# Entry stage: the start value of the output rows (bias plus gathered node features) is built by DMA fills and accumulating gathers instead of a Vector add

A Trainium2 kernel in raw Bass, reviewed for correctness before it was run.

## The reference

~~~python
import numpy as np
import jax
import jax.numpy as jnp
def _softmax(x, axis=-1):
    return jax.nn.softmax(x, axis=axis)
def _gelu(x):
    return jax.nn.gelu(x, approximate=True)
def _silu(x):
    return jax.nn.silu(x)
def _sigmoid(x):
    return jax.nn.sigmoid(x)
def _layernorm(x, axis=-1, eps=1e-05):
    m = jnp.mean(x, axis=axis, keepdims=True)
    v = jnp.var(x, axis=axis, keepdims=True)
    return (x - m) / jnp.sqrt(v + eps)
def _scatter_add(tgt, idx, src, axis=0):
    return tgt.at[idx].add(src)
def _segment_sum(src, seg, n):
    return jax.ops.segment_sum(src, seg, n)
kernel_name = 'mk_gnn_resnorm_d4_gnn_r32_118aaa'
def setup_inputs(seed: int=0):
    np.random.seed(seed)
    _w = jnp.asarray
    def _rec_inputs():
        import jax
        import jax.numpy as jnp
        _gk = jax.random.key(seed)
        x = -0.0001006 + 1 * jax.random.normal(jax.random.fold_in(_gk, 1), (50000, 96), jnp.float32)
        src = jax.random.randint(jax.random.fold_in(_gk, 2), (50000,), 0, 50000, jnp.int32)
        dst = jax.random.randint(jax.random.fold_in(_gk, 3), (50000,), 0, 50000, jnp.int32)
        _o = jnp.argsort(dst, stable=True)
        src = src[_o]
        dst = dst[_o]
        edge_attr_32 = 0.000196303 + 1.00016 * jax.random.normal(jax.random.fold_in(_gk, 12), (50000, 32), jnp.float32)
        return (x, src, dst, edge_attr_32)
    x, src, dst, edge_attr_32 = _rec_inputs()
    def _L0_gnn_setup():
        import jax, jax.numpy as jnp
        import numpy as np
        N_NODES = 50000
        N_EDGES = 25000
        D_FEAT = 96
        OUT_DIM = 96
        key = jax.random.key(seed)
        k1, k2, k3, k4 = jax.random.split(key, 4)
        x = jax.random.normal(k1, (N_NODES, D_FEAT), dtype=jnp.float32)
        W = jax.random.normal(k2, (D_FEAT, OUT_DIM), dtype=jnp.float32) / np.sqrt(D_FEAT)
        b = jnp.zeros((OUT_DIM,), dtype=jnp.float32)
        src = jax.random.randint(k3, (N_EDGES,), 0, N_NODES, dtype=jnp.int64)
        dst = jax.random.randint(k4, (N_EDGES,), 0, N_NODES, dtype=jnp.int64)
        return {'x': x, 'W': W, 'b': b, 'src': src, 'dst': dst}
    _L0_gnn_all = _L0_gnn_setup()
    _L0_gnn_in = {k: v for k, v in _L0_gnn_all.items() if k in ('W', 'b')}
    del _L0_gnn_all
    def _L1_gnn_setup():
        import jax, jax.numpy as jnp
        import numpy as np
        N, E = (50000, 25000)
        DIN = DOUT = 96
        DE = 32
        def _egnn_conv(x, src, dst, edge_attr, W_msg, W_edge, W_root, b):
            msg = x[src] @ W_msg + edge_attr @ W_edge
            agg = jax.ops.segment_max(msg, dst, num_segments=x.shape[0])
            agg = jnp.where(jnp.isneginf(agg), 0.0, agg)
            return agg + x @ W_root + b
        key = jax.random.key(seed)
        ks = jax.random.split(key, 10)
        rn = lambda k, sh, sc: jax.random.normal(k, sh, jnp.float32) * sc
        return {'X': rn(ks[0], (N, DIN), 1.0), 'edge_index': jax.random.randint(ks[1], (2, E), 0, N, jnp.int32), 'edge_attr': rn(ks[2], (E, DE), 1.0), 'W1_msg': rn(ks[3], (DIN, DOUT), DIN ** (-0.5)), 'W1_edge': rn(ks[4], (DE, DOUT), DE ** (-0.5)), 'W1_root': rn(ks[5], (DIN, DOUT), DIN ** (-0.5)), 'b1': jnp.zeros((DOUT,), jnp.float32), 'W2_msg': rn(ks[6], (DOUT, DOUT), DOUT ** (-0.5)), 'W2_edge': rn(ks[7], (DE, DOUT), DE ** (-0.5)), 'W2_root': rn(ks[8], (DOUT, DOUT), DOUT ** (-0.5)), 'b2': jnp.zeros((DOUT,), jnp.float32)}
    _L1_gnn_all = _L1_gnn_setup()
    _L1_gnn_in = {k: v for k, v in _L1_gnn_all.items() if k in ('W1_msg', 'W1_edge', 'W1_root', 'b1', 'W2_msg', 'W2_edge', 'W2_root', 'b2')}
    del _L1_gnn_all
    def _L2_gnn_setup():
        import jax, jax.numpy as jnp
        import numpy as np
        EPS = 1e-07
        BETA = 1.0
        key = jax.random.key(seed)
        k1, k2, k3, k4 = jax.random.split(key, 4)
        N, E, D_IN, D_OUT = (50000, 25000, 96, 96)
        feat = jax.random.normal(k1, (N, D_IN), dtype=jnp.float32)
        src = jax.random.randint(k2, (E,), 0, N, dtype=jnp.int32)
        dst = jax.random.randint(k3, (E,), 0, N, dtype=jnp.int32)
        W = jax.random.normal(k4, (D_IN, D_OUT), dtype=jnp.float32) / np.sqrt(D_IN)
        b = jnp.zeros((D_OUT,), dtype=jnp.float32)
        return {'feat': feat, 'src': src, 'dst': dst, 'W': W, 'b': b}
    _L2_gnn_all = _L2_gnn_setup()
    _L2_gnn_in = {k: v for k, v in _L2_gnn_all.items() if k in ('W', 'b')}
    del _L2_gnn_all
    def _L3_gnn_setup():
        import jax, jax.numpy as jnp
        import numpy as np
        N_NODES = 50000
        N_EDGES = 25000
        D_IN = 96
        D_OUT = 96
        NEG_SLOPE = 0.2
        key = jax.random.key(seed)
        k1, k2, k3, k4, k5 = jax.random.split(key, 5)
        x = jax.random.normal(k1, (N_NODES, D_IN), dtype=jnp.float32)
        W = jax.random.normal(k2, (D_IN, D_OUT), dtype=jnp.float32) * (1.0 / np.sqrt(D_IN))
        att_src = jax.random.normal(k3, (D_OUT,), dtype=jnp.float32) * 0.1
        att_dst = jax.random.normal(k4, (D_OUT,), dtype=jnp.float32) * 0.1
        bias = jnp.zeros((D_OUT,), dtype=jnp.float32)
        edge_index = jax.random.randint(k5, (2, N_EDGES), 0, N_NODES, dtype=jnp.int64)
        return {'x': x, 'W': W, 'att_src': att_src, 'att_dst': att_dst, 'bias': bias, 'edge_index': edge_index}
    _L3_gnn_all = _L3_gnn_setup()
    _L3_gnn_in = {k: v for k, v in _L3_gnn_all.items() if k in ('W', 'att_src', 'att_dst', 'bias')}
    del _L3_gnn_all
    return {'x': x, 'src': src, 'dst': dst, 'edge_attr_32': edge_attr_32, 'L0_gnn_W': _L0_gnn_in['W'], 'L0_gnn_b': _L0_gnn_in['b'], 'L1_gnn_W1_msg': _L1_gnn_in['W1_msg'], 'L1_gnn_W1_edge': _L1_gnn_in['W1_edge'], 'L1_gnn_W1_root': _L1_gnn_in['W1_root'], 'L1_gnn_b1': _L1_gnn_in['b1'], 'L1_gnn_W2_msg': _L1_gnn_in['W2_msg'], 'L1_gnn_W2_edge': _L1_gnn_in['W2_edge'], 'L1_gnn_W2_root': _L1_gnn_in['W2_root'], 'L1_gnn_b2': _L1_gnn_in['b2'], 'L2_gnn_W': _L2_gnn_in['W'], 'L2_gnn_b': _L2_gnn_in['b'], 'L3_gnn_W': _L3_gnn_in['W'], 'L3_gnn_att_src': _L3_gnn_in['att_src'], 'L3_gnn_att_dst': _L3_gnn_in['att_dst'], 'L3_gnn_bias': _L3_gnn_in['bias']}
def reference(x, src, dst, edge_attr_32, L0_gnn_W, L0_gnn_b, L1_gnn_W1_msg, L1_gnn_W1_edge, L1_gnn_W1_root, L1_gnn_b1, L1_gnn_W2_msg, L1_gnn_W2_edge, L1_gnn_W2_root, L1_gnn_b2, L2_gnn_W, L2_gnn_b, L3_gnn_W, L3_gnn_att_src, L3_gnn_att_dst, L3_gnn_bias):
    import jax
    import jax.numpy as jnp
    def _L0_gnn_ref(x, W, b, src, dst):
        import jax, jax.numpy as jnp
        import numpy as np
        N_NODES = 50000
        N_EDGES = 25000
        D_FEAT = 96
        OUT_DIM = 96
        ones = jnp.ones(src.shape[0], dtype=x.dtype)
        deg_out = jax.ops.segment_sum(ones, src, num_segments=N_NODES)
        deg_in = jax.ops.segment_sum(ones, dst, num_segments=N_NODES)
        inv_sqrt_out = jnp.where(deg_out > 0, jax.lax.rsqrt(deg_out), 0.0)
        inv_sqrt_in = jnp.where(deg_in > 0, jax.lax.rsqrt(deg_in), 0.0)
        h = x @ W
        coef = inv_sqrt_out[src] * inv_sqrt_in[dst]
        msg = h[src] * coef[:, None]
        agg = jax.ops.segment_sum(msg, dst, num_segments=N_NODES)
        return agg + b
    def _L1_gnn_ref(X, edge_index, edge_attr, W1_msg, W1_edge, W1_root, b1, W2_msg, W2_edge, W2_root, b2):
        import jax, jax.numpy as jnp
        import numpy as np
        N, E = (50000, 25000)
        DIN = DOUT = 96
        DE = 32
        def _egnn_conv(x, src, dst, edge_attr, W_msg, W_edge, W_root, b):
            msg = x[src] @ W_msg + edge_attr @ W_edge
            agg = jax.ops.segment_max(msg, dst, num_segments=x.shape[0])
            agg = jnp.where(jnp.isneginf(agg), 0.0, agg)
            return agg + x @ W_root + b
        src, dst = (edge_index[0], edge_index[1])
        c1 = jax.nn.leaky_relu(_egnn_conv(X, src, dst, edge_attr, W1_msg, W1_edge, W1_root, b1))
        c2 = jax.nn.leaky_relu(_egnn_conv(c1, src, dst, edge_attr, W2_msg, W2_edge, W2_root, b2))
        return c2
    def _L2_gnn_ref(feat, src, dst, W, b):
        import jax, jax.numpy as jnp
        import numpy as np
        EPS = 1e-07
        BETA = 1.0
        N = feat.shape[0]
        m = jax.nn.relu(feat[src]) + EPS
        logits = BETA * m
        seg_max = jax.ops.segment_max(logits, dst, num_segments=N)
        ex = jnp.exp(logits - seg_max[dst])
        denom = jax.ops.segment_sum(ex, dst, num_segments=N)
        a = ex / denom[dst]
        msg = jax.ops.segment_sum(a * m, dst, num_segments=N)
        feats = feat + msg
        return feats @ W + b
    def _L3_gnn_ref(x, W, att_src, att_dst, bias, edge_index):
        import jax, jax.numpy as jnp
        import numpy as np
        N_NODES = 50000
        N_EDGES = 25000
        D_IN = 96
        D_OUT = 96
        NEG_SLOPE = 0.2
        N = x.shape[0]
        h = x @ W
        loops = jnp.arange(N, dtype=edge_index.dtype)
        src = jnp.concatenate([edge_index[0], loops])
        dst = jnp.concatenate([edge_index[1], loops])
        a_src = h @ att_src
        a_dst = h @ att_dst
        e = jax.nn.leaky_relu(a_src[src] + a_dst[dst], NEG_SLOPE)
        m = jax.ops.segment_max(e, dst, num_segments=N)
        e = jnp.exp(e - m[dst])
        denom = jax.ops.segment_sum(e, dst, num_segments=N)
        alpha = e / (denom[dst] + 1e-16)
        out = jax.ops.segment_sum(h[src] * alpha[:, None], dst, num_segments=N)
        return jnp.tanh(out + bias)
    edge_index = jnp.stack([src, dst])
    x = _layernorm(x + _L0_gnn_ref(x, L0_gnn_W, L0_gnn_b, src, dst), axis=-1)
    x = _layernorm(x + _L1_gnn_ref(x, edge_index, edge_attr_32, L1_gnn_W1_msg, L1_gnn_W1_edge, L1_gnn_W1_root, L1_gnn_b1, L1_gnn_W2_msg, L1_gnn_W2_edge, L1_gnn_W2_root, L1_gnn_b2), axis=-1)
    x = _layernorm(x + _L2_gnn_ref(x, src, dst, L2_gnn_W, L2_gnn_b), axis=-1)
    x = _layernorm(x + _L3_gnn_ref(x, L3_gnn_W, L3_gnn_att_src, L3_gnn_att_dst, L3_gnn_bias, edge_index), axis=-1)
    return x
_drawn_inputs = setup_inputs
def setup_inputs(seed=0):
    import zlib
    import numpy as np
    out = dict(_drawn_inputs(seed))
    spreads = {'L0_gnn_b': (0.0, 0.1),
     'L1_gnn_b1': (0.0, 0.1),
     'L1_gnn_b2': (0.0, 0.1),
     'L2_gnn_b': (0.0, 0.1),
     'L3_gnn_bias': (0.0, 0.1)}
    factors = {}
    for name, (base, spread) in spreads.items():
        noise = np.random.default_rng([zlib.crc32(name.encode()), seed]).standard_normal(out[name].shape)
        drawn = base * np.exp(spread * noise) if base else spread * noise
        out[name] = jnp.asarray(drawn.astype(out[name].dtype))
    for name, factor in factors.items():
        out[name] = (out[name] * factor).astype(out[name].dtype)
    return out
~~~

## The kernel before

This version passed the check below.

Parts that the change does not touch are left out, as marked.

~~~python
import numpy as np
import concourse.bass as bass
from concourse import mybir
from contextlib import ExitStack
F32 = mybir.dt.float32
I32 = mybir.dt.int32
F16 = mybir.dt.float16
ALU = mybir.AluOpType
ACT = mybir.ActivationFunctionType
D = 96
DE = 32
Q = 8
N_NODES = 50000
N_EDGES = 50000
K = 392
NP = 128 * K
EP = NP
NCH = K // Q
FIX = K
TR = EP + 128
YW = D + 2
COUNT, ROW = D, D + 1
BITS = 9
BIG = 1.0e38
FAR = 1 << 20
LN_EPS = 1e-5
MSG_EPS = 1e-7
LEAK = 0.01
LEAK_ATT = 0.2
assert N_NODES == N_EDGES and NCH * Q == K and K < 1 << BITS
class Kept:
    pass
class Stage(ExitStack):
# ... lines 34 to 36 left out
    def sem(self, name):
        self.sems.append(self.enter_context(self.nc.semaphore(name)))
        return self.sems[-1]
def tiles(c):
    return Q if c < NCH else 1
def cols(c):
    return slice(c * Q, c * Q + tiles(c))
def rows(table, c):
    if c < NCH:
        return table[0:EP, :].rearrange("(p k) d -> p k d", p=128)[:, c * Q:(c + 1) * Q, :]
    return table[EP:TR, :].rearrange("(p k) d -> p k d", k=1)
STARTS = [b * Q for b in range(NCH - 1)] + [K - 8, K - 4, K - 2, K, K + 1]
NL = len(STARTS) - 2
# ... lines 50 to 60 left out
def fours(c):
    return sum((width(i) + 3) // 4 for i in range(c))
class Landed:
    def __init__(self, k, name, slots):
# ... lines 65 to 70 left out
def entering(step):
    return range(NCH - 1, NL) if step == NCH - 1 else range(step, min(step + 1, NCH - 1))
def due(step, late):
    return [step] if 0 <= step < NL else [NL] if step == NL + late else []
def kept_in(s, slots):
    return sum(STARTS[c] // Q % slots == s for c in range(NL))
def rounds(n, s, of):
    return (n - s + of - 1) // of
# ... lines 79 to 115 left out
def segment_kernel(nc, x, src_k, dst_ext, dst_before, starts, edge_k, W0, b0, W1m, W1e, W1r, b1, W2m, W2e, W2r, b2,
                   Wg, bg, Wa, att, ba, out):
    ctx = ExitStack()
    with ctx:
        def sb(name, shape, dt=F32):
            return ctx.enter_context(nc.sbuf_tensor(name, shape, dt))
        def sem(name):
            return ctx.enter_context(nc.semaphore(name))
        dram = lambda name, shape: nc.dram_tensor(name, shape, F32).ap()
# ... lines 125 to 142 left out
        k.src = sb("src", [128, K], I32)
        k.nidx = sb("nidx", [128, K + 1], I32)
        k.dstf = sb("dstf", [128, K])
        k.next_same = sb("next_same", [128, K])
# ... lines 147 to 159 left out
        k.O = sb("O", [128, K + 1, D])
        entry(nc, k, first, x, dst_before, starts, xs, b0)
        layer0(nc, k, second, first, xs, h0, t1, r1, W0, W1m, W1r, b1)
        first.close()
# ... lines 164 to 171 left out
def numbering(nc, k, stage, src_k, dst_ext):
    EXACT = 3
    ctx = ExitStack()
    with ctx:
        def sb(name, shape, dt=F32):
            return ctx.enter_context(nc.sbuf_tensor("nu_" + name, shape, dt))
        def ps(name):
            return ctx.enter_context(nc.psum_tensor("nu_" + name, [128, 512], F32))
# ... lines 180 to 205 left out
        E = sb("E", [128, K])
        psC, psU, psO = ps("psC"), ps("psU"), ps("psO")
        table = nc.dram_tensor("nu_table", (NP + K, 1), F32).ap()
        windows_of = table[0:NP, :].rearrange("(p k) d -> p (k d)", p=128)
# ... lines 210 to 215 left out
        upto_ready = sem("upto_ready")
        tallied = sem("tallied")
        padded = sem("padded")
        start_known = sem("start_known")
# ... lines 220 to 237 left out
        def _(pool):
# ... lines 239 to 250 left out
            pool.wait_ge(zeroed, 2)
            pool.affine_select(out=k.before[:, :], in_=k.before[:, :], compare_op=ALU.is_gt, fill=0.0,
                               base=0, pattern=[[1, 128]], channel_multiplier=-1).then_inc(consts, 1)
            pool.affine_select(out=k.ident[:, :], in_=k.ident[:, :], compare_op=ALU.not_equal, fill=1.0,
                               base=0, pattern=[[-1, 128]], channel_multiplier=1).then_inc(consts, 1)
            pool.wait_ge(start_known, 1)
            pool.wait_ge(padded, 16)
            pool.wait_ge(in_table, 16)
            pool.indirect_dma_start(E[:, :], None, windows_of,
                                    bass.IndirectOffsetOnAxis(first_free[:, 0:1], 1)).then_inc(windows, 16)
        @block.vector
        def _(dve):
# ... lines 263 to 307 left out
            for c in range(NCH):
                if c >= 2:
                    dve.wait_ge(tallied, c - 1)
                for q in range(EXACT):
                    dve.tensor_scalar(hot_lo[:, c % 2, q, :], k.iota_lo[:, :],
                                      lo[:, c * Q + q:c * Q + q + 1], None, ALU.is_equal)
                dve.tensor_tensor(hot_hi[:, c % 2, :, :], k.iota_hi[:, :].unsqueeze(1).to_broadcast([128, Q, 128]),
                                  hi[:, cols(c)].unsqueeze(2).to_broadcast([128, Q, 128]), ALU.is_equal)\
                   .then_inc(hot_ready, 1)
                if c == 1:
                    amounts()
                if c % 5 == 4:
                    compress(c // 5)
            dve.wait_ge(tallied, NCH)
            dve.tensor_tensor_scan(summed[:, :], psC[:, 0:K], g[:, :], 0.0, ALU.add, ALU.max)
            dve.tensor_scalar(half_all[:, :], psU[:, K - 1:K], 0.5, None, ALU.mult)
            dve.drain()
# ... lines 325 to 338 left out
            dve.drain()
            dve.tensor_copy(k.nidx[:, 0:K], E[:, :])
            dve.tensor_copy(k.nidx[:, FIX:FIX + 1], k.dstf[:, 0:1])
        @block.scalar
        def _(act):
            act.wait_ge(consts, 7)
            act.wait_ge(keyed, 1)
            for c in range(NCH):
                if c >= 2:
                    act.wait_ge(tallied, c - 1)
                for q in range(EXACT, Q):
                    made = act.activation(hot_lo[:, c % 2, q, :], k.iota_lo[:, :], ACT.Sign,
                                          bias=from_lo[:, c * Q + q:c * Q + q + 1])
                made.then_inc(upto_ready, 1)
        @block.tensor
        def _(pe):
            pe.wait_ge(consts, 7)
            pe.wait_ge(totals, 1)
            pe.matmul(psO[:, 0:1], k.before[:, :], upto[:, K - 1:K], start=True, stop=True).then_inc(offsets, 1)
            for c in range(NCH):
                pe.wait_ge(hot_ready, c + 1)
                for q in range(EXACT):
                    pe.matmul(psC[:, 0:K], hot_hi[:, c % 2, q, :], hot_lo[:, c % 2, q, :],
                              start=c + q == 0, stop=c == NCH - 1 and q == EXACT - 1)
                pe.wait_ge(upto_ready, c + 1)
                for q in range(EXACT, Q):
                    done = pe.matmul(psU[:, 0:K], hot_hi[:, c % 2, q, :], hot_lo[:, c % 2, q, :],
                                     start=c == 0 and q == EXACT, stop=c == NCH - 1 and q == Q - 1)
                done.then_inc(tallied, 1)
            pe.wait_ge(row_sums, 1)
            pe.matmul(psO[:, 1:2], k.before[:, :], summed[:, K - 1:K], start=True, stop=True).then_inc(row_offs, 1)
def entry(nc, k, stage, x, dst_before, starts, xs, b0):
    RING = 8
    HOT = 4
    NHOT = K // HOT
    YRING = 4
    HELD_BACK = NCH - 7
    ctx = ExitStack()
    with ctx:
        def sb(name, shape, dt=F32):
            return ctx.enter_context(nc.sbuf_tensor("en_" + name, shape, dt))
        def ps(name, banks=1):
            return ctx.enter_context(nc.psum_tensor("en_" + name, [128, banks * 512], F32))
        def sem(name):
            return stage.sem("en_" + name)
        dprev = sb("dprev", [128, 1], I32)
        ends = sb("ends", [128, 2, 128], I32)
        f = sb("f", [128, K + 1])
        s_hi = sb("s_hi", [128, K])
        s_from = sb("s_from", [128, K])
        hi = sb("hi", [128, K + 1])
        lo = sb("lo", [128, K + 1])
        t = sb("t", [128, K + 1])
        ti = sb("ti", [128, K + 1], I32)
        dcol = sb("dcol", [128, 1])
        after = sb("after", [128, 128])
        shifted = sb("shifted", [D, 128])
        row = sb("row", [128, K])
        inv_out = sb("inv_out", [128, K])
        b0r = sb("b0r", [128, D])
        y = sb("y", [128, YRING, Q, YW])
        spare = k.O[:, HELD_BACK * Q:K, :].rearrange("p a b -> p (a b)")
        halves = lambda at, n: spare[:, at // 2:(at + n) // 2].bitcast(F16)
        width = 2 * HOT * K
        hot_s_lo = halves(0, width).rearrange("p (u q j) -> p u q j", u=2, q=HOT)
        hot_lo = halves(width, width).rearrange("p (u q j) -> p u q j", u=2, q=HOT)
        hot_s_hi, hot_hi, hot_hi_p, hot_hi_k = (
            halves(2 * width + i * 2 * HOT * 128, 2 * HOT * 128).rearrange("p (u q j) -> p u q j", u=2, q=HOT)
            for i in range(4))
        psS, psA, psB, psI, psC = ps("psS"), ps("psA"), ps("psB"), ps("psI"), ps("psC")
        iota_lo, iota_hi = psI[:, 0:K // 2].bitcast(F16), psI[:, K // 2:K // 2 + 64].bitcast(F16)
        factor, b0p = psC[:, 0:K], psC[:, K:K + D]
        loaded = sem("loaded")
        consts = sem("consts")
        keyed = sem("keyed")
        s_signs = sem("s_signs")
        s_hot = sem("s_hot")
        s_tallied = sem("s_tallied")
        hot = sem("hot")
        weighted_p = sem("weighted_p")
        weighted_k = sem("weighted_k")
        tallied = sem("tallied")
        floored = sem("floored")
        rooted = sem("rooted")
        placed_rows = sem("placed_rows")
        copied_b = sem("copied_b")
        x_in = [sem(f"x_in{u}") for u in range(YRING)]
        scaled = sem("scaled")
        headed = sem("headed")
        x_out = [sem(f"x_out{u}") for u in range(YRING)]
        placed = [k.sem(f"en_placed{s}") for s in range(RING)]
        block = ctx.enter_context(nc.Block())
        @block.sync
        def _(sp):
            sp.dma_start(dprev[:, :], dst_before).then_inc(loaded, 16)
            sp.dma_start(ends[:, 0, :], starts[0:1, :].to_broadcast([128, 128])).then_inc(loaded, 16)
            sp.dma_start(ends[:, 1, :], starts[1:2, :].to_broadcast([128, 128])).then_inc(loaded, 16)
            sp.dma_start(b0r[:, :], b0.to_broadcast([128, D])).then_inc(loaded, 16)
            def load(c):
                u = c % YRING
                if c >= YRING:
                    sp.wait_ge(x_out[u], 16 * (c // YRING))
                sp.dma_start(y[:, u, :, 0:D], rows(x, c)).then_inc(x_in[u], 16)
            for c in range(YRING - 1):
                load(c)
            for c in range(NCH):
                sp.wait_ge(scaled, c + 1)
                sp.wait_ge(headed, c + 1)
                sp.dma_start(rows(xs, c), y[:, c % YRING, :, :]).then_inc(x_out[c % YRING], 16)
                if c + YRING - 1 < NCH:
                    load(c + YRING - 1)
            for u in range(YRING):
                sp.wait_ge(x_out[u], 16 * rounds(NCH, u, YRING))
        @block.gpsimd
        def _(pool):
            pool.memset(after[:, :], 1.0).then_inc(consts, 1)
            pool.wait_ge(consts, 1)
            pool.affine_select(out=after[:, :], in_=after[:, :], compare_op=ALU.is_gt, fill=0.0,
                               base=0, pattern=[[-1, 128]], channel_multiplier=1).then_inc(consts, 1)
            for c in range(NCH + 1):
                if c >= RING:
                    pool.wait_ge(placed[c % RING], 128 * (c // RING))
                if c == HELD_BACK:
                    pool.wait_ge(s_tallied, NHOT)
                    pool.wait_ge(tallied, NHOT + 1)
                for q in range(tiles(c)):
                    at = c * Q + q
                    pool.indirect_dma_start(k.O[:, at, :], None, x,
                                            bass.IndirectOffsetOnAxis(k.nidx[:, at:at + 1], 0))\
                        .then_inc(placed[c % RING], 16)
        @block.vector
        def _(dve):
            dve.tensor_copy(psI[:, 0:K // 2], k.iota_lo[:, :].bitcast(F32))
            dve.tensor_copy(psI[:, K // 2:K // 2 + 64], k.iota_hi[:, :].bitcast(F32))
            dve.tensor_copy(f[:, 0:K], k.src[:, :])
            dve.drain()
            split(dve, f[:, 0:K], s_hi[:, :], lo[:, 0:K], t[:, 0:K], ti[:, 0:K])
            dve.drain()
            dve.tensor_scalar(s_from[:, :], lo[:, 0:K], -1.0, 0.5, ALU.mult, ALU.add).then_inc(keyed, 1)
            dve.wait_ge(loaded, 64)
            dve.wait_ge(consts, 2)
            dve.tensor_tensor(k.no_carry[:, :], k.dstf[:, 0:1], dprev[:, :], ALU.is_equal)
            dve.tensor_tensor(k.cont[:, 1:K], k.dstf[:, 1:K], k.dstf[:, 0:K - 1], ALU.is_equal)
            dve.memset(k.cont[:, 0:1], 0.0)
            dve.drain()
            dve.tensor_copy(t[:, 1:K], k.cont[:, 1:K])
            dve.tensor_copy(t[:, 0:1], k.no_carry[:, :])
            dve.drain()
            dve.tensor_tensor_scan(f[:, 0:K], t[:, 0:K], t[:, 0:K], 1.0, ALU.mult, ALU.mult)
            dve.tensor_scalar(k.no_carry[:, :], k.no_carry[:, :], -1.0, BIG, ALU.add, ALU.mult)
            dve.drain()
            dve.tensor_scalar(t[:, 0:K], k.next_same[:, :], -1.0, 1.0, ALU.mult, ALU.add)
            dve.tensor_scalar(k.restart[:, :], k.cont[:, :], -1.0, BIG, ALU.add, ALU.mult)
            dve.drain()
            dve.tensor_tensor(k.dead[:, :], f[:, 0:K], t[:, 0:K], ALU.mult)
            dve.drain()
            dve.tensor_tensor(k.lastok[:, :], t[:, 0:K], k.dead[:, :], ALU.subtract)
            dve.scalar_tensor_tensor(hi[:, 0:K], k.dead[:, :], 1.0, k.iota_lo[:, :], ALU.mult, ALU.mult,
                                     accum_out=dcol[:, :])
            dve.scalar_tensor_tensor(lo[:, 0:K], k.dead[:, :], 1.0, k.dead[:, :], ALU.mult, ALU.mult,
                                     accum_out=k.has_dead[:, :])
            dve.tensor_scalar(row[:, :], k.dead[:, :], -1.0, 1.0, ALU.mult, ALU.add)
            dve.tensor_copy(f[:, :], k.nidx[:, :])
            dve.drain()
            split(dve, f[:, :], hi[:, :], lo[:, :], t[:, :], ti[:, :])
            dve.drain()
            dve.scalar_tensor_tensor(hi[:, 0:K], hi[:, 0:K], 1.0, row[:, :], ALU.add, ALU.mult)
            dve.scalar_tensor_tensor(hi[:, FIX:FIX + 1], hi[:, FIX:FIX + 1], 1.0, k.has_dead[:, :],
                                     ALU.add, ALU.mult)
            dve.drain()
            dve.tensor_scalar(hi[:, :], hi[:, :], -1.0, None, ALU.add)
            dve.drain()
            for c in range(NHOT + 1):
                u, n = c % 2, HOT if c < NHOT else 1
                at = slice(c * HOT, c * HOT + n)
                alike = lambda keys: (iota_hi.unsqueeze(1).to_broadcast([128, n, 128]),
                                      keys[:, at].unsqueeze(2).to_broadcast([128, n, 128]), ALU.is_equal)
                if c < NHOT:
                    if c >= 2:
                        dve.wait_ge(s_tallied, c - 1)
                    dve.tensor_tensor(hot_s_hi[:, u, :, :], *alike(s_hi)).then_inc(s_hot, 1)
                if c >= 2:
                    dve.wait_ge(tallied, c - 1)
                dve.tensor_tensor(hot_hi[:, u, 0:n, :], *alike(hi)).then_inc(hot, 1)
                for q in range(n):
                    dve.tensor_scalar(hot_lo[:, u, q, :], iota_lo, lo[:, c * HOT + q:c * HOT + q + 1],
                                      None, ALU.is_equal)
                dve.drain()
                column = iota_lo if c < NHOT else k.pid
                at = slice(c * HOT, c * HOT + n) if c < NHOT else slice(0, 1)
                dve.tensor_tensor(hot_hi_k[:, u, 0:n, :], hot_hi[:, u, 0:n, :],
                                  column[:, at].unsqueeze(2).to_broadcast([128, n, 128]), ALU.mult)\
                   .then_inc(weighted_k, 1)
            dve.memset(y[:, :, :, COUNT:COUNT + 1], 1.0)
            dve.wait_ge(s_tallied, NHOT)
            dve.tensor_copy(t[:, 0:K], psS[:, 0:K])
            dve.drain()
            dve.tensor_tensor(inv_out[:, 1:K], t[:, 1:K], t[:, 0:K - 1], ALU.subtract)
            dve.tensor_tensor(inv_out[:, 0:1], t[:, 0:1], t[:, K - 1:K], ALU.add)
            dve.drain()
            dve.tensor_scalar(inv_out[:, :], inv_out[:, :], 0.5, 1.0, ALU.mult, ALU.max).then_inc(floored, 1)
            dve.wait_ge(rooted, 1)
            dve.reciprocal(factor, inv_out[:, :])
            dve.tensor_copy(b0p, b0r[:, :])
            dve.wait_ge(tallied, NHOT + 1)
            dve.wait_ge(copied_b, 1)
            dve.drain()
            dve.scalar_tensor_tensor(row[:, :], psA[:, 0:K], float(K), row[:, :], ALU.mult, ALU.add)\
               .then_inc(placed_rows, 1)
            for c in range(NCH + 1):
                if c < NCH:
                    u = c % YRING
                    dve.wait_ge(x_in[u], 16 * (c // YRING + 1))
                    dve.tensor_tensor(y[:, u, :, 0:D], y[:, u, :, 0:D],
                                      factor[:, c * Q:(c + 1) * Q].unsqueeze(2).to_broadcast([128, Q, D]),
                                      ALU.mult).then_inc(scaled, 1)
                dve.wait_ge(placed[c % RING], 128 * (c // RING) + 16 * tiles(c))
                dve.tensor_tensor(k.O[:, cols(c), :], k.O[:, cols(c), :],
                                  b0p.unsqueeze(1).to_broadcast([128, tiles(c), D]), ALU.add)
            dve.tensor_tensor(k.hrow[:, :], dcol[:, :], k.pid_k[:, :], ALU.add)
            dve.scalar_tensor_tensor(k.carry_from[:, :], ends[:, 0, :], k.dstf[:, K - 1:K], k.before[:, :],
                                     ALU.is_equal, ALU.mult)
            dve.scalar_tensor_tensor(k.carry_into[:, :], ends[:, 1, :], k.dstf[:, 0:1], after[:, :],
                                     ALU.is_equal, ALU.mult)
            dve.memset(shifted[:, 0:1], 0.0)
            dve.tensor_tensor(shifted[:, 1:128], ends[0:D, 1, 0:127], ends[0:D, 0, 1:128], ALU.is_equal)
            dve.tensor_tensor(k.through[:, :], ends[0:D, 0, :], ends[0:D, 1, :], ALU.is_equal)
            dve.drain()
            dve.tensor_tensor(k.through[:, :], k.through[:, :], shifted[:, :], ALU.mult)
            dve.drain()
            dve.tensor_scalar(k.through[:, :], k.through[:, :], -1.0, BIG, ALU.add, ALU.mult)
            dve.tensor_scalar(t[:, FIX:FIX + 1], k.has_dead[:, :], -1.0, 1.0, ALU.mult, ALU.add)
            dve.tensor_copy(t[:, 0:K], k.dead[:, :])
            dve.drain()
            dve.scalar_tensor_tensor(k.nidx[:, :], t[:, :], float(FAR), f[:, :], ALU.mult, ALU.add)
        @block.scalar
        def _(act):
            act.wait_ge(keyed, 1)
            for c in range(NHOT + 1):
                u, n = c % 2, HOT if c < NHOT else 1
                if c < NHOT:
                    if c >= 2:
                        act.wait_ge(s_tallied, c - 1)
                    for q in range(HOT):
                        made = act.activation(hot_s_lo[:, u, q, :], k.iota_lo[:, :], ACT.Sign,
                                              bias=s_from[:, c * HOT + q:c * HOT + q + 1])
                    made.then_inc(s_signs, 1)
                act.wait_ge(hot, c + 1)
                act.activation(hot_hi_p[:, u, 0:n, :], hot_hi[:, u, 0:n, :], ACT.Copy,
                               scale=k.pid[:, :] if c < NHOT else 128.0).then_inc(weighted_p, 1)
            act.wait_ge(floored, 1)
            act.activation(inv_out[:, :], inv_out[:, :], ACT.Sqrt).then_inc(rooted, 1)
            act.wait_ge(tallied, NHOT + 1)
            act.activation(row[:, :], psB[:, 0:K], ACT.Copy).then_inc(copied_b, 1)
            act.wait_ge(placed_rows, 1)
            for c in range(NCH):
                u = c % YRING
                if c >= YRING:
                    act.wait_ge(x_out[u], 16 * (c // YRING))
                act.activation(y[:, u, :, ROW], row[:, c * Q:(c + 1) * Q], ACT.Copy).then_inc(headed, 1)
        @block.tensor
        def _(pe):
            for c in range(NHOT + 1):
                u, n = c % 2, HOT if c < NHOT else 1
                first, final = c == 0, c == NHOT
                if c < NHOT:
                    pe.wait_ge(s_hot, c + 1)
                    pe.wait_ge(s_signs, c + 1)
                    for q in range(HOT):
                        done = pe.matmul(psS[:, 0:K], hot_s_hi[:, u, q, :], hot_s_lo[:, u, q, :],
                                         start=c + q == 0, stop=c * HOT + q == K - 1)
                    done.then_inc(s_tallied, 1)
                pe.wait_ge(weighted_p, c + 1)
                pe.wait_ge(weighted_k, c + 1)
                for q in range(n):
                    pe.matmul(psA[:, 0:K], hot_hi_p[:, u, q, :], hot_lo[:, u, q, :], start=first and q == 0, stop=final)
                for q in range(n):
                    done = pe.matmul(psB[:, 0:K], hot_hi_k[:, u, q, :], hot_lo[:, u, q, :],
                                     start=first and q == 0, stop=final)
                done.then_inc(tallied, 1)
def layer0(nc, k, stage, old, xs, hist, t1, r1, W0, Wm, Wr, b):
    SLOTS = 4
    HALF = Q // 2
    ctx = ExitStack()
    with ctx:
        def sb(name, shape, dt=F32):
            return ctx.enter_context(nc.sbuf_tensor("l0_" + name, shape, dt))
        def ps(name, banks):
            return ctx.enter_context(nc.psum_tensor("l0_" + name, [128, banks * 512], F32))
# ... lines 628 to 631 left out
        G = sb("G", [128, SLOTS, Q, YW])
        F = sb("F", [128, 1, YW])
# ... lines 634 to 642 left out
        N = psN[:, :].rearrange("p (q d) -> p q d", q=Q)
        P = psP[:, :].rearrange("p (b d) -> p b d", b=4)
# ... lines 645 to 666 left out
        tile = lambda c: place(G, c) if c < NL else F[:, :, :]
        parts = lambda c: [range(a, min(a + HALF, width(c))) for a in range(0, width(c), HALF)]
        LAST = NL + 2
        block = ctx.enter_context(nc.Block())
        @block.sync
        def _(sp):
# ... lines 673 to 677 left out
            for t in range(LAST + 1):
                for h in range(NCH, NL) if t == NCH else range(t, min(t + 1, NCH)):
                    sp.wait_ge(chained, h + 1)
                    sp.dma_start(part_of(hist, h), tile(h)).then_inc(kept[STARTS[h] // Q % SLOTS], 16)
# ... lines 682 to 690 left out
        def _(pool):
            for c in range(NL):
# ... lines 693 to 698 left out
                for q in range(width(c)):
                    at = STARTS[c] + q
                    pool.indirect_dma_start(tile(c)[:, q, :], None, xs,
                                            bass.IndirectOffsetOnAxis(k.src[:, at:at + 1], 0))\
                        .then_inc(gathered.of(c), 16)
            for s in range(SLOTS):
                pool.wait_ge(kept[s], 16 * kept_in(s, SLOTS))
            pool.indirect_dma_start(F[:, 0, :], None, hist, bass.IndirectOffsetOnAxis(k.hrow[:, 0:1], 0))\
                .then_inc(headed, 16)
        @block.vector
        def _(dve):
            dve.memset(w[D:D + 1, 0:D], 0.0)
            dve.memset(xT[D:D + 1, :, :], 1.0).then_inc(ready, 1)
            def chain(c):
                dve.wait_ge(gathered.of(c), gathered.by(c))
                S = tile(c)
# ... lines 715 to 760 left out
        def _(act):
# ... lines 762 to 781 left out
            def take(c):
# ... lines 783 to 786 left out
                if c < NL:
                    to = tr_out[:, u, :, :].rearrange("p (b q) d -> p b (q d)", b=4)
                    for a in range(0, width(c) // 2, 2):
                        z = min(a + 2, width(c) // 2)
                        last = act.activation(to[:, a:z, :], P[:, a:z, 0:4 * D], ACT.Copy)
                    last.then_inc(taken, 1)
# ... lines 793 to 795 left out
            for t in range(LAST + 1):
                for i in range(2):
                    if t >= 2 and i < len(parts(t - 2)):
                        copy(t - 2, i, psX, xT, turned_x, multiplied, copied_x)
                    if t < NL and i < len(parts(t)):
                        copy(t, i, psS, sT, turned_s, mixed, copied_s)
                if t < NL:
# ... lines 803 to 814 left out
        def _(pe):
# ... lines 816 to 843 left out
            for t in range(LAST + 1):
# ... lines 845 to 847 left out
                for i in range(2):
                    if t >= 2 and i < len(parts(t - 2)):
                        turn_x(t - 2, i)
                    if t < NL and i < len(parts(t)):
                        turn_s(t, i)
                if t >= 2:
# ... lines 854 to 859 left out
def layer1(nc, k, stage, old, name, table, root_rows, hist, edge_k, We, to, node):
    first = name == "a"
    SLOTS = 4
    HELD = 3
    ctx = ExitStack()
    with ctx:
        def sb(tag, shape, dt=F32):
            return ctx.enter_context(nc.sbuf_tensor(f"l1{name}_{tag}", shape, dt))
        def ps(tag, banks):
            return ctx.enter_context(nc.psum_tensor(f"l1{name}_{tag}", [128, banks * 512], F32))
# ... lines 870 to 872 left out
        G = sb("G", [128, SLOTS, Q, D])
        F = sb("F", [128, 1, D])
        R = sb("R", [128, HELD, Q, D])
# ... lines 876 to 878 left out
        if first:
# ... lines 880 to 884 left out
            P = psP[:, :].rearrange("p (q d) -> p q d", q=Q)
# ... lines 886 to 893 left out
        WAYS = 1 if first else 2
        psE = [ps(f"psE{u}", 2) for u in range(WAYS)]
        E = [half[:, :].rearrange("p (q d) -> p q d", q=Q) for half in psE]
# ... lines 897 to 919 left out
        V = lambda c: E[STARTS[c] // Q % WAYS][:, STARTS[c] % Q:STARTS[c] % Q + width(c), 0:D]
        LAST = NL + 1
# ... lines 922 to 968 left out
        def _(pool):
            for c in range(NL):
# ... lines 971 to 975 left out
                for q in range(width(c)):
                    at = STARTS[c] + q
                    pool.indirect_dma_start(tile(c)[:, q, :], None, table,
                                            bass.IndirectOffsetOnAxis(k.src[:, at:at + 1], 0))\
                        .then_inc(gathered.of(c), 16)
            for s in range(SLOTS):
                pool.wait_ge(kept[s], 16 * kept_in(s, SLOTS))
            pool.indirect_dma_start(F[:, 0, :], None, hist, bass.IndirectOffsetOnAxis(k.hrow[:, 0:1], 0))\
                .then_inc(headed, 16)
        @block.vector
        def _(dve):
# ... lines 987 to 990 left out
            def chain(c):
                S = tile(c)
# ... lines 993 to 1054 left out
            for t in range(LAST + 1):
                if t < NCH:
                    chain(t)
                if not first and t == NCH - 1:
                    for c in range(NCH, NL):
                        chain(c)
                if not first and t >= 1:
                    factors(t - 1)
                if not first and t >= NL:
                    weigh(t - 1)
                if t == NL:
                    close()
                if t < NL + 1:
                    join(t)
                if first and t == NCH - 1:
                    for c in range(NCH, NL):
                        chain(c)
                if not first and 1 <= t < NL:
                    weigh(t - 1)
        @block.scalar
# ... lines 1075 to 1119 left out
        def _(pe):
            pe.wait_ge(weights, 64 if first else 16)
            pe.wait_ge(ready, 1)
            def edges(c):
# ... lines 1124 to 1130 left out
                for a in range(0, width(c), 4):
                    n, at = min(4, width(c) - a), STARTS[c] % Q + a
                    if not first:
                        pe.matmul(V(c)[:, a:a + n, :], k.ident[:, :], tile(c)[:, a:a + n, :], start=True, stop=False,
# ... lines 1135 to 1159 left out
            for t in range(LAST + 1):
                if first and t >= 1:
                    multiply(t - 1)
                for c in entering(t + 1):
                    edges(c)
                if t == NL:
                    close()
                if first and t < NL + 1:
                    turn_rows(t)
def layer2(nc, k, stage, old, table, hist, t4, Wg, bg, Wa, att, ba):
    SLOTS = 3
    W2 = 2 * D
    ctx = ExitStack()
    with ctx:
        def sb(name, shape, dt=F32):
            return ctx.enter_context(nc.sbuf_tensor("l2_" + name, shape, dt))
        def ps(name, banks):
            return ctx.enter_context(nc.psum_tensor("l2_" + name, [128, banks * 512], F32))
# ... lines 1178 to 1183 left out
        G = sb("G", [128, SLOTS, Q, W2])
        F = sb("F", [128, 1, W2])
# ... lines 1186 to 1196 left out
        N = psN[:, :].rearrange("p (q d) -> p q d", q=Q)
        W4 = D + 2
        PACK = 5
# ... lines 1200 to 1202 left out
        def parts(n):
            return [(0, min(n, PACK), P0)] + ([(PACK, n, P1)] if n > PACK else [])
        weights = sem("weights")
        ready = sem("ready")
# ... lines 1207 to 1231 left out
        LATE = 0
        LAST = NL + LATE + 6
# ... lines 1234 to 1254 left out
        def _(pool):
            for c in range(NL):
# ... lines 1257 to 1260 left out
                for q in range(width(c)):
                    at = STARTS[c] + q
                    pool.indirect_dma_start(tile(c)[:, q, :], None, table,
                                            bass.IndirectOffsetOnAxis(k.src[:, at:at + 1], 0))\
                        .then_inc(gathered.of(c), 16)
            for s in range(SLOTS):
                pool.wait_ge(kept[s], 16 * kept_in(s, SLOTS))
            pool.indirect_dma_start(F[:, 0, :], None, hist, bass.IndirectOffsetOnAxis(k.hrow[:, 0:1], 0))\
                .then_inc(headed, 16)
        @block.vector
        def _(dve):
# ... lines 1272 to 1278 left out
            def chain(c):
                S = tile(c)
# ... lines 1281 to 1438 left out
def layer3(nc, k, stage, t4, hist, out):
    SLOTS = 4
    W3 = D + 1
    SCORE, TOP = D, D + 1
    ctx = ExitStack()
    with ctx:
        def sb(name, shape, dt=F32):
            return ctx.enter_context(nc.sbuf_tensor("l3_" + name, shape, dt))
        def ps(name):
            return ctx.enter_context(nc.psum_tensor("l3_" + name, [128, 512], F32))
        def sem(name):
            return stage.sem("l3_" + name)
        G = sb("G", [128, SLOTS, Q, YW])
        F = sb("F", [128, 1, YW])
        H = sb("H", [128, 2, Q, YW])
# ... lines 1454 to 1468 left out
        X = sb("X", [128, 128])
        XT = sb("XT", [128, 128])
# ... lines 1471 to 1477 left out
        psY = ctx.enter_context(nc.psum_tensor("l3_psY", [128, 1024], F32))
# ... lines 1479 to 1485 left out
        scored = sem("scored")
        scaled = sem("scaled")
        exped = sem("exped")
        chained = sem("chained")
# ... lines 1490 to 1507 left out
        LAST = NL + 1
# ... lines 1509 to 1521 left out
        def _(pool):
            def gather(c):
# ... lines 1524 to 1528 left out
                for q in range(width(c)):
                    at = STARTS[c] + q
                    pool.indirect_dma_start(tile(c)[:, q, :], None, t4,
                                            bass.IndirectOffsetOnAxis(k.src[:, at:at + 1], 0))\
                        .then_inc(gathered.of(c), 16)
            def head():
                for s in range(SLOTS):
                    pool.wait_ge(kept[s], 16 * kept_in(s, SLOTS))
                pool.indirect_dma_start(F[:, 0, :], None, hist, bass.IndirectOffsetOnAxis(k.hrow[:, 0:1], 0))\
                    .then_inc(headed, 16)
            def scatter(c):
                u = c % 2
                pool.wait_ge(normed, c + 1)
                for q in range(width(c)):
                    at = STARTS[c] + q
                    pool.indirect_dma_start(out, bass.IndirectOffsetOnAxis(k.nidx[:, at:at + 1], 0),
                                            k.O[:, at, :], None, bounds_check=NP - 1,
                                            oob_is_err=False).then_inc(scattered[u], 16)
            for t in range(NL + 3):
                for c in range(NCH - 1, NL) if t == NCH - 1 else range(t, min(t + 1, NCH - 1)):
                    gather(c)
                if t == NL:
# ... lines 1551 to 1553 left out
            for u in range(2):
                pool.wait_ge(scattered[u], 16 * sum(width(c) for c in range(u, NL + 1, 2)))
        @block.vector
        def _(dve):
# ... lines 1558 to 1573 left out
            def score(c):
                u, at, n = c % 2, STARTS[c], width(c)
                S = tile(c)
# ... lines 1577 to 1601 left out
            def chain(c):
                S, u = tile(c), c % 2
                dve.wait_ge(scaled, c + 1)
                for q in range(width(c)):
                    if c or q:
# ... lines 1607 to 1636 left out
            def weigh(c):
# ... lines 1638 to 1645 left out
                dve.tensor_tensor(share[:, u, :, 0:n], ex[:, u, 2:4, 0:n],
                                  total[:, 0:n].unsqueeze(1).to_broadcast([128, 2, n]), ALU.mult)\
                   .then_inc(weighed, 1)
            def join(c):
# ... lines 1650 to 1683 left out
        def _(act):
            def exps(c):
# ... lines 1686 to 1691 left out
                for q in range(n):
                    last = act.activation(tile(c)[:, q, 0:W3], tile(c)[:, q, 0:W3], ACT.Copy,
                                          scale=ex[:, u, 1, q:q + 1])
                last.then_inc(scaled, 1)
            def close():
                u = NL % 2
# ... lines 1698 to 1750 left out
def kernel(**inputs):
# ... lines 1752 to 1755 left out
    def put(name, array):
        arrays[name] = np.ascontiguousarray(array)
        return nc.dram_tensor(name, arrays[name].shape, mybir.dt.from_np(arrays[name].dtype),
# ... lines 1759 to 1777 left out
    out = nc.dram_tensor("out", (NP, D), F32, kind="ExternalOutput").ap()
# ... lines 1779 to 1782 left out
~~~

## The change

The entry stage must leave `k.O` holding `x[nidx] + b0` for every output column. Instead of gathering rows and adding the bias on the Vector engine, the sync queue fills `k.O` with `b0` in groups of seven chunks, and the Pool gathers then add `x` rows on top with `compute_op=ALU.add`. The last group lies over the scratch for the one-hot tiles, so its fill waits until both tallies are over. This frees the Vector loop of one pass over `k.O` and drops the bias copies in SBUF and PSUM.

~~~diff
--- before.py
+++ after.py
@@ -372,8 +372,9 @@
     HOT = 4
     NHOT = K // HOT
     YRING = 4
     HELD_BACK = NCH - 7
+    FILL = 7
     ctx = ExitStack()
     with ctx:
         def sb(name, shape, dt=F32):
             return ctx.enter_context(nc.sbuf_tensor("en_" + name, shape, dt))
@@ -394,9 +395,8 @@
         after = sb("after", [128, 128])
         shifted = sb("shifted", [D, 128])
         row = sb("row", [128, K])
         inv_out = sb("inv_out", [128, K])
-        b0r = sb("b0r", [128, D])
         y = sb("y", [128, YRING, Q, YW])
         spare = k.O[:, HELD_BACK * Q:K, :].rearrange("p a b -> p (a b)")
         halves = lambda at, n: spare[:, at // 2:(at + n) // 2].bitcast(F16)
         width = 2 * HOT * K
@@ -406,9 +406,9 @@
             halves(2 * width + i * 2 * HOT * 128, 2 * HOT * 128).rearrange("p (u q j) -> p u q j", u=2, q=HOT)
             for i in range(4))
         psS, psA, psB, psI, psC = ps("psS"), ps("psA"), ps("psB"), ps("psI"), ps("psC")
         iota_lo, iota_hi = psI[:, 0:K // 2].bitcast(F16), psI[:, K // 2:K // 2 + 64].bitcast(F16)
-        factor, b0p = psC[:, 0:K], psC[:, K:K + D]
+        factor = psC[:, 0:K]
         loaded = sem("loaded")
         consts = sem("consts")
         keyed = sem("keyed")
         s_signs = sem("s_signs")
@@ -424,24 +424,34 @@
         copied_b = sem("copied_b")
         x_in = [sem(f"x_in{u}") for u in range(YRING)]
         scaled = sem("scaled")
         headed = sem("headed")
+        filled = [sem(f"filled{g}") for g in range(HELD_BACK // FILL + 1)]
         x_out = [sem(f"x_out{u}") for u in range(YRING)]
         placed = [k.sem(f"en_placed{s}") for s in range(RING)]
         block = ctx.enter_context(nc.Block())
         @block.sync
         def _(sp):
             sp.dma_start(dprev[:, :], dst_before).then_inc(loaded, 16)
             sp.dma_start(ends[:, 0, :], starts[0:1, :].to_broadcast([128, 128])).then_inc(loaded, 16)
             sp.dma_start(ends[:, 1, :], starts[1:2, :].to_broadcast([128, 128])).then_inc(loaded, 16)
-            sp.dma_start(b0r[:, :], b0.to_broadcast([128, D])).then_inc(loaded, 16)
+            def fill(g):
+                first = g * FILL * Q
+                end = min(first + FILL * Q, K) if g < HELD_BACK // FILL else K + 1
+                sp.dma_start(k.O[:, first:end, :], b0.unsqueeze(1).to_broadcast([128, end - first, D]))\
+                  .then_inc(filled[g], 16)
             def load(c):
                 u = c % YRING
                 if c >= YRING:
                     sp.wait_ge(x_out[u], 16 * (c // YRING))
                 sp.dma_start(y[:, u, :, 0:D], rows(x, c)).then_inc(x_in[u], 16)
             for c in range(YRING - 1):
                 load(c)
+            for g in range(HELD_BACK // FILL):
+                fill(g)
+            sp.wait_ge(s_tallied, NHOT)
+            sp.wait_ge(tallied, NHOT + 1)
+            fill(HELD_BACK // FILL)
             for c in range(NCH):
                 sp.wait_ge(scaled, c + 1)
                 sp.wait_ge(headed, c + 1)
                 sp.dma_start(rows(xs, c), y[:, c % YRING, :, :]).then_inc(x_out[c % YRING], 16)
@@ -457,16 +467,17 @@
                                base=0, pattern=[[-1, 128]], channel_multiplier=1).then_inc(consts, 1)
             for c in range(NCH + 1):
                 if c >= RING:
                     pool.wait_ge(placed[c % RING], 128 * (c // RING))
-                if c == HELD_BACK:
-                    pool.wait_ge(s_tallied, NHOT)
-                    pool.wait_ge(tallied, NHOT + 1)
+                if c % FILL == 0 and c <= HELD_BACK:
+                    pool.wait_ge(filled[c // FILL], 16)
                 for q in range(tiles(c)):
                     at = c * Q + q
                     pool.indirect_dma_start(k.O[:, at, :], None, x,
-                                            bass.IndirectOffsetOnAxis(k.nidx[:, at:at + 1], 0))\
-                        .then_inc(placed[c % RING], 16)
+                                            bass.IndirectOffsetOnAxis(k.nidx[:, at:at + 1], 0),
+                                            compute_op=ALU.add).then_inc(placed[c % RING], 16)
+            for s in range(RING):
+                pool.wait_ge(placed[s], 16 * sum(tiles(c) for c in range(s, NCH + 1, RING)))
         @block.vector
         def _(dve):
             dve.tensor_copy(psI[:, 0:K // 2], k.iota_lo[:, :].bitcast(F32))
             dve.tensor_copy(psI[:, K // 2:K // 2 + 64], k.iota_hi[:, :].bitcast(F32))
@@ -474,9 +485,9 @@
             dve.drain()
             split(dve, f[:, 0:K], s_hi[:, :], lo[:, 0:K], t[:, 0:K], ti[:, 0:K])
             dve.drain()
             dve.tensor_scalar(s_from[:, :], lo[:, 0:K], -1.0, 0.5, ALU.mult, ALU.add).then_inc(keyed, 1)
-            dve.wait_ge(loaded, 64)
+            dve.wait_ge(loaded, 48)
             dve.wait_ge(consts, 2)
             dve.tensor_tensor(k.no_carry[:, :], k.dstf[:, 0:1], dprev[:, :], ALU.is_equal)
             dve.tensor_tensor(k.cont[:, 1:K], k.dstf[:, 1:K], k.dstf[:, 0:K - 1], ALU.is_equal)
             dve.memset(k.cont[:, 0:1], 0.0)
@@ -538,24 +549,21 @@
             dve.drain()
             dve.tensor_scalar(inv_out[:, :], inv_out[:, :], 0.5, 1.0, ALU.mult, ALU.max).then_inc(floored, 1)
             dve.wait_ge(rooted, 1)
             dve.reciprocal(factor, inv_out[:, :])
-            dve.tensor_copy(b0p, b0r[:, :])
             dve.wait_ge(tallied, NHOT + 1)
             dve.wait_ge(copied_b, 1)
             dve.drain()
             dve.scalar_tensor_tensor(row[:, :], psA[:, 0:K], float(K), row[:, :], ALU.mult, ALU.add)\
                .then_inc(placed_rows, 1)
-            for c in range(NCH + 1):
-                if c < NCH:
-                    u = c % YRING
-                    dve.wait_ge(x_in[u], 16 * (c // YRING + 1))
-                    dve.tensor_tensor(y[:, u, :, 0:D], y[:, u, :, 0:D],
-                                      factor[:, c * Q:(c + 1) * Q].unsqueeze(2).to_broadcast([128, Q, D]),
-                                      ALU.mult).then_inc(scaled, 1)
-                dve.wait_ge(placed[c % RING], 128 * (c // RING) + 16 * tiles(c))
-                dve.tensor_tensor(k.O[:, cols(c), :], k.O[:, cols(c), :],
-                                  b0p.unsqueeze(1).to_broadcast([128, tiles(c), D]), ALU.add)
+            for c in range(NCH):
+                u, n = c % YRING, tiles(c)
+                dve.wait_ge(x_in[u], 16 * (c // YRING + 1))
+                dve.tensor_tensor(y[:, u, 0:n, 0:D], y[:, u, 0:n, 0:D],
+                                  factor[:, cols(c)].unsqueeze(2).to_broadcast([128, n, D]),
+                                  ALU.mult).then_inc(scaled, 1)
+            for s in range(RING):
+                dve.wait_ge(placed[s], 16 * sum(tiles(c) for c in range(s, NCH + 1, RING)))
             dve.tensor_tensor(k.hrow[:, :], dcol[:, :], k.pid_k[:, :], ALU.add)
             dve.scalar_tensor_tensor(k.carry_from[:, :], ends[:, 0, :], k.dstf[:, K - 1:K], k.before[:, :],
                                      ALU.is_equal, ALU.mult)
             dve.scalar_tensor_tensor(k.carry_into[:, :], ends[:, 1, :], k.dstf[:, 0:1], after[:, :],
~~~

## The check

The check is the build for the chip, then a run in the instruction-level simulator with its race detector on. The run must end, and the outputs must be finite and agree with the reference within bounds. The ways it can end:

A. it passes
B. a data race: two accesses to the same memory (SBUF, PSUM or DRAM) that nothing orders, a PSUM bank conflict among them
C. a semaphore race: a wait that different increments can meet, or an increment or clear that is not ordered with a wait and can change what the wait sees
D. deadlock or hang: instructions wait on each other for ever, whether the build finds the cycle, the simulator stops, or the run times out
E. NaN or inf turns up in an output or on the way
F. wrong values: finite, but they differ from the reference by more than the check allows
G. a read of memory that was never written or still holds another tile's data, or an access out of bounds
H. the build refuses the kernel: no space, an operand or instruction that the hardware rules do not allow, or a check of the builder such as low-precision accumulation
I. the chip stops the program with an error

## The review, before the run

**Fill against accumulating gather (highest risk).** An accumulate reads its destination, so every column must be filled first.
- With K=392, Q=8, NCH=49, `HELD_BACK` is 42 and `HELD_BACK // FILL` is 6.
- `fill(0..5)` covers columns 0–55, 56–111, and so on to 280–335. `fill(6)` covers 336–392, because `end` is `K + 1` there. All 393 columns are written once.
- Pool waits under `if c % FILL == 0 and c <= HELD_BACK`, so at c = 0, 7, ..., 42 for `filled[0..6]`. Chunk 49, the FIX column, follows `filled[6]` in program order.
- Each `filled[g]` gets one DMA of +16 and is waited at 16, so no other increment can meet the wait.
- The gathers write disjoint columns, and each names a partition row once, so no two accumulates touch the same bytes.

**Scratch under `spare`.** `spare` is columns 336–391, exactly inside group 6. The one-hot tiles take 2·3136 + 4·1024 = 10368 halves, or 5184 of 5376 floats. `fill(6)` follows `sp.wait_ge(s_tallied, NHOT)` and `sp.wait_ge(tallied, NHOT + 1)`. PE raises these after waiting on `s_hot`, `s_signs`, `weighted_p` and `weighted_k`, so all DVE and ACT uses of the scratch are behind them. Pool formerly relied on the same two waits. Group 5 ends at column 335 and does not overlap.

**Deadlock.** SP now blocks on the tallies before its store loop.
- The tallies need `loaded` (three DMAs, 48, matching `dve.wait_ge(loaded, 48)`) and `consts`, both produced without SP's later work.
- `scaled` and `headed` come only after `placed_rows`, hence after the tallies, so SP gives up nothing it needed earlier.
- The first three loads are issued before the wait. Pool's early chunks need only fills 0–5, which have no wait before them.

**`placed` counts.**
- Ring gate: `128 * (c // RING)` equals everything issued so far in that slot, since only chunk 49 is short.
- Final waits: slot 0 has seven full chunks (896), slot 1 has six plus one tile (784), slots 2–7 have six (768). That is 56+49+288 = 393 DMAs.
- DVE and Pool both wait on these totals, which only full completion can reach.

**`k.nidx` reuse.** DVE rewrites `k.nidx` with FAR at the end of the stage. The waits on all eight `placed` slots come before it, so no gather is still reading offsets. Later users of `k.O` come after these waits and the end of the block.

**Vector loop.** `tiles(c)` is 8 for c < 49 and `cols(c)` equals the old slice, so the scaling is unchanged. The `dve.drain()` between `reciprocal(factor, ...)` and its readers is still there. `b0r` and `b0p` have no remaining use. `psC` now holds only `factor`.

**Fill DMA shape.** `b0.to_broadcast([128, D])` was accepted before, which points to `b0` being [1, D]. Unsqueezed it is [1, 1, D], broadcast to [128, 56 or 57, 96] with zero steps on the source. The Trainium skill's "DMA: Bandwidth & Descriptors" allows a repeated source and forbids only a repeated destination. The largest fill is 128·57 = 7296 runs, about 456 per engine, far below the limit.

**Accumulate support.** That same page ties DMA accumulation to the Pool queue and speaks of direct and indirect accumulates with SBUF destinations. The gathers are issued from `pool`, in fp32 on both sides, with no cast.

**Numerics.** `b0 + x` in fp32 matches the former `x + b0`. Indices and row bounds are the same as before.

**Resources.** Seven semaphores are added and 384 bytes per partition are freed. The stage's own list stays near thirty.

**Least trusted place.** `compute_op=ALU.add` on a gather form (offset on the source) is new in the code shown. If the builder refused it, or the simulator copied instead of adding, the result would be H or F. Nothing in the code points that way.

A 84%, B 3%, C 2%, D 2%, E 1%, F 3%, G 1%, H 4%, I 0%.

Forecast: A.

## The result

The version passed the check. It also gave the right result on a Trainium2 chip.

## Which parts matter

Each of these was run through the same check:

- the change without its part at lines 444 to 463 (from `for c in range(NCH):`) of the kernel before: read memory that it had not written, or went out of bounds ("RuntimeError: Attempt to read data for sbuf tensor O (id: 53) accessed memory that's potentially conflicting with /   - nu_dcur (line 177, ")

## Why

**Each accumulate has a destination to read.** With `compute_op=ALU.add` a gather reads `k.O` before it writes. `HELD_BACK` is 42 and `FILL` is 7, so `fill(0)` to `fill(5)` cover columns 0 to 335. `fill(6)` covers 336 to 392, because `end` is `K + 1` for the last group. Pool waits with `pool.wait_ge(filled[c // FILL], 16)` at c = 0, 7, ..., 42, and chunk 49 follows the last of these in program order.

The run with a part left out bears on this point. Lines 444 to 463 of the old kernel are where the fill calls and SP's tally waits were inserted and where Pool's waits were replaced. Without that part nothing fills `k.O`, while the gathers still accumulate. The check then stopped with "Attempt to read data for sbuf tensor O" and named `nu_dcur`, a tensor of the earlier numbering stage, as potentially conflicting. So the simulator does model the read, and the fills are what makes it legal.

A fill of `K` columns instead of `K + 1` would leave the FIX column unwritten for the last gather (not run).

**Fill before gather.** The two are separate DMAs, so only a completion semaphore orders them. Each `filled[g]` receives one increment of 16 and is waited at 16. No other fill can meet that wait. One shared semaphore for the seven fills, several of them in flight, would let early completions of one fill count for another (not run).

**Scratch under the last group.** The one-hot tiles lie in `spare`, columns 336 to 391. SP passes `sp.wait_ge(s_tallied, NHOT)` and `sp.wait_ge(tallied, NHOT + 1)` before `fill(HELD_BACK // FILL)`. The matmuls that raise those counts are the last readers of the scratch. Pool no longer waits on the tallies itself; it inherits the order through `filled[6]`. Issuing that fill with the other six would leave it unordered against the hot tiles in use (not run).

**No cycle from SP's new waits.** In SP's code the first three loads and six fills stand before the tally waits, and the stores stand after them. The tallies need constants and keys, which Pool and DVE make without SP's later work, and the three `loaded` DMAs, which SP issues first. `dve.wait_ge(loaded, 48)` matches those three; leaving it at 64 would have stopped DVE for ever (not run).

**Completion and reuse.** Pool's ring wait `128 * (c // RING)` is exact, since only chunk 49 is short. DVE's last waits ask for 896 in slot 0, 784 in slot 1 and 768 in each of the others. The counts come to 393 DMAs, and a slot's total can be met only when all its gathers have landed. These waits stand before DVE overwrites `k.nidx`, from which the gathers take their offsets.

**Numbers.** The sum is the same two fp32 values, with the bias already in place. Destination columns are distinct, so no two accumulates meet on one byte.

**Not settled.** The part left out took away the fills, SP's tally waits and Pool's `filled` waits together. No run shows which single wait the race detector would have missed or caught.

## On a chip

A simulator pass leaves open how the read and the later write of an accumulating DMA interleave with other DMAs on the chip; the Trainium skill's "DMA: Bandwidth & Descriptors" says nothing holds the bytes in between, and that the completion semaphore is the remedy. The code waits on that semaphore for every fill, and the stated run on a Trainium2 chip gave the right result. That one right result does not prove the ordering of every timing.

## The review in hindsight

The forecast was right. The deciding step was "An accumulate reads its destination, so every column must be filled first", followed by the column ranges up to 392 and the Pool gates at c = 0, 7, ..., 42. The run without the fills failed on exactly that read.

The tracing of `spare` to group 6, and of SP's order against the tallies, closed the other two serious suspicions by code lines.

One small weakness lies in the ranking. The least trusted place was whether the builder or simulator supports `compute_op` on a gather, with H and F as its outcomes. The way of failing that this design really courts is a read of stale bytes in `k.O`, case G, which got 1%. That low number was justified by the count, but the review did not say that a missed column outside the scratch would show up as G.

## What to carry to other kernels

When a plain DMA write becomes an accumulating one, its destination becomes an input: check that every element, the short last chunk included, is written first and that the accumulate waits for that write's full completion count. Give each fill in flight its own semaphore, as the skill advises for each slot in flight. If the destination overlaps scratch, the wait that guarded the old write must move to the fill, which is now the first writer.
